# A change to a kernel

A Trainium2 kernel in Tile for eight cores. Each change is traced through the code before it is run; then its result is given, and at the end why.

## The inputs

From the reference program:

~~~python
kernel_name = 'mk_xattn_ffn_d1_seqx_r8_72af74'
~~~

The reference program's inputs, by name, type and shape, before any split over the cores:

~~~text
x: bfloat16 [4, 512, 128]
ctx_1024: bfloat16 [4, 77, 128]
L0_xattn_Wq: bfloat16 [128, 128]
L0_xattn_Wk: bfloat16 [128, 128]
L0_xattn_Wv: bfloat16 [128, 128]
L0_xattn_gru_wih: bfloat16 [384, 128]
L0_xattn_gru_whh: bfloat16 [384, 128]
L0_xattn_gru_bih: bfloat16 [384]
L0_xattn_gru_bhh: bfloat16 [384]
L0_xattn_slot_norm_w: bfloat16 [128]
L0_xattn_input_norm_w: bfloat16 [128]
L0_ffn_Wg: bfloat16 [128, 8]
L0_ffn_Wu: bfloat16 [8, 128, 256]
L0_ffn_Wd: bfloat16 [8, 256, 128]
L0_ffn_W1: bfloat16 [128, 256]
L0_ffn_W2: bfloat16 [256, 128]
~~~

## The kernel

This version passes the check below.

~~~python
import concourse.bass as bass
import concourse.tile as tile
from concourse import mybir
from concourse.libnrt import (
    PhysicalAddress,
    get_dma_mask_from_physical,
    logical_to_physical_core_id,
)
from concourse.masks import make_identity
F32 = mybir.dt.float32
BF = mybir.dt.bfloat16
ALU = mybir.AluOpType
ACTF = mybir.ActivationFunctionType
AX = mybir.AxisListType
ENG = mybir.EngineType
P = 128
D = 128
M = 77
H = 256
E = 8
SCALE = D ** -0.5
EPS_HI, EPS_LO = 9.98377799987793e-07, 1.622538547962904e-09
LN_SCALE = -0.5 * 4.852030263919617
LN_SET = "natural_log_exp_and_others"
TANH_SET = "exp_and_others"
GELU_SET = "gelu_and_others"
def input_shard_spec():
    return {
        "x": (("core_a", "core_b"), "hbm", None),
        "ctx_1024": (("core_a", "core_b"), None, None),
    }
def route(arm, rank, n, skew=False):
    base = arm.logical - arm.logical % 8
    dst = logical_to_physical_core_id(base + rank, arm.node_id_4, trn_type="TRN2")
    mask = get_dma_mask_from_physical(int(arm) % 128, dst)
    got = [e for e in range(16) if mask >> e & 1]
    got = got[-n:] if skew else got[:n]
    assert len(got) == n
    return PhysicalAddress.from_phys(dst).pnc, sum(1 << e for e in got)
def kernel(tc: tile.TileContext, ins: dict, outs: list) -> None:
    nc = tc.nc
    ins = {k: v[:] for k, v in ins.items()}
    x = ins["x"]
    ctx = ins["ctx_1024"]
    out = outs[0][:]
    V, S, G, T = nc.vector, nc.scalar, nc.gpsimd, nc.tensor
    from contextlib import ExitStack
    es = ExitStack()
    with es:
        es.enter_context(tc.manual_schedule(engines={ENG.PE, ENG.Activation, ENG.DVE, ENG.SP}))
        cst = es.enter_context(tc.sbuf_pool(name="cst", bufs=1))
        wk = es.enter_context(tc.sbuf_pool(name="wk", bufs=2))
        xt = cst.tile([P, 2, D], BF, name="xt")
        ctx_sb = cst.tile([M, D], BF, name="ctx_sb")
        wk_ = cst.tile([P, D], BF, name="wk_")
        wq_ = cst.tile([P, D], BF, name="wq_")
        wv_ = cst.tile([P, D], BF, name="wv_")
        wih = cst.tile([P, 3, D], BF, name="wih")
        whh = cst.tile([P, 3, D], BF, name="whh")
        brow = cst.tile([2, 3, D], BF, name="brow")
        bhn = cst.tile([P, 1], BF, name="bhn")
        wn0 = cst.tile([P, 1], BF, name="wn0")
        wn1 = cst.tile([P, 1], BF, name="wn1")
        wg = cst.tile([P, E], BF, name="wg")
        wu = cst.tile([P, E + 1, 2 * D], BF, name="wu")
        wd = cst.tile([P, E + 1, 2, D], BF, name="wd")
        nc.sync.dma_start(out=xt[:], in_=x[0].rearrange("(t p) d -> p t d", t=2))
        S.dma_start(out=wq_[:], in_=ins["L0_xattn_Wq"])
        nc.sync.dma_start(out=wk_[:], in_=ins["L0_xattn_Wk"])
        nc.sync.dma_start(out=wn1[:], in_=ins["L0_xattn_input_norm_w"].rearrange("(d o) -> d o", o=1))
        S.dma_start(out=ctx_sb[:], in_=ctx[0])
        nc.sync.dma_start(out=wn0[:], in_=ins["L0_xattn_slot_norm_w"].rearrange("(d o) -> d o", o=1))
        nc.sync.dma_start(out=wih[:], in_=ins["L0_xattn_gru_wih"].rearrange("(c p) d -> p c d", p=P))
        nc.sync.dma_start(out=wv_[:], in_=ins["L0_xattn_Wv"])
        nc.sync.dma_start(out=whh[:], in_=ins["L0_xattn_gru_whh"].rearrange("(c p) d -> p c d", p=P))
        nc.sync.dma_start(out=brow[0:1], in_=ins["L0_xattn_gru_bih"].rearrange("(o c d) -> o c d", o=1, c=3))
        nc.sync.dma_start(out=brow[1:2], in_=ins["L0_xattn_gru_bhh"].rearrange("(o c d) -> o c d", o=1, c=3))
        nc.sync.dma_start(out=bhn[:], in_=ins["L0_xattn_gru_bhh"][2 * D : 3 * D].rearrange("(d o) -> d o", o=1))
        nc.sync.dma_start(out=wg[:], in_=ins["L0_ffn_Wg"])
        def load_ffn():
            V.memset(wu[:, 0, 0:2], 0.0)
            nc.sync.dma_start(out=wu[:, 0:E], in_=ins["L0_ffn_Wu"].rearrange("e d f -> d e f"))
            nc.sync.dma_start(out=wu[:, E], in_=ins["L0_ffn_W1"])
            nc.sync.dma_start(out=wd[:, 0:E], in_=ins["L0_ffn_Wd"].rearrange("e (p c) d -> p e c d", c=2))
            nc.sync.dma_start(out=wd[:, E], in_=ins["L0_ffn_W2"].rearrange("(p c) d -> p c d", c=2))
        S.preload_act_table_set(LN_SET)
        idb = cst.tile([P, P], BF, name="idb")
        make_identity(nc, idb[:])
        every = [cst.tile([64, 8, 2, D], BF, name=f"every{t}") for t in range(2)]
        ones = cst.tile([P, P], BF, name="ones")
        V.memset(ones[:], 1.0)
        rcv = cst.tile([M, 6], F32, name="rcv")
        V.memset(rcv[:], 0.0)
        e1 = cst.tile([P, 2], F32, name="e1")
        V.memset(e1[:, 0:1], 1e-11)
        V.memset(e1[:, 1:2], 1e-5)
        eps6 = cst.tile([P, 1], F32, name="eps6")
        V.memset(eps6[:], 1e-6)
        lns = cst.tile([M, 1], F32, name="lns")
        V.memset(lns[:], LN_SCALE)
        invd = cst.tile([P, P], BF, name="invd")
        V.memset(invd[:], 1.0 / D)
        half = cst.tile([2, H], BF, name="half")
        V.memset(half[:], 0.5)
        onr = cst.tile([2, H], BF, name="onr")
        V.memset(onr[:], 1.0)
        cmat = cst.tile([P, P], BF, name="cmat")
        nhalf = cst.tile([P, 2], F32, name="nhalf")
        V.memset(nhalf[:], -0.5)
        epsr = cst.tile([1, P], F32, name="epsr")
        V.memset(epsr[:], 1.0)
        epl = cst.tile([2, M], BF, name="epl")
        V.memset(epl[:], EPS_LO)
        V.memset(epl[0:1], EPS_HI)
        eps2 = cst.tile([1, 2], F32, name="eps2")
        V.memset(eps2[:], 1e-6)
        epsd = cst.tile([2, D], BF, name="epsd")
        V.memset(epsd[:], 3.7103891372680664e-06)
        V.memset(epsd[0:1], 0.0031585693359375)
        snd = cst.tile([M, 6], F32, name="snd")
        for t in range(2):
            G.tensor_copy(every[t][0:1, 0, 0, 0:1], idb[0:1, 0:1])
            G.memset(every[t][:].rearrange("q r u d -> q (r u d)").bitcast(F32), 0.0)
        cc = es.enter_context(
            tc.collective(replica_groups=[list(range(8))], shared_outs=[rcv[:], every[0][:], every[1][:]], sems=8)
        )
        def swap(km, kz):
            n = 2
            for arm in tc.SwitchCoreId([ENG.Pool], n=512):
                pnc, mask = route(arm, (arm.logical % 8) ^ 1, n)
                for k in (km, kz):
                    cc.remote_dma(
                        rcv[:, k : k + 1], snd[:, k : k + 1], remote_sem=cc.sems[k],
                        pid=pnc, routing_id=arm.pa.rid, dma_engine_mask=mask,
                    )
            for k in (km, kz):
                cc.wait_inc(cc.sems[k], n, acquire=[rcv[:, k : k + 1]])
        gmat = cst.tile([P, M], BF, name="gmat")
        vw = cst.tile([M, 3 * D], BF, name="vw")
        whT = cst.tile([P, 3, D], BF, name="whT")
        wiT = cst.tile([P, 3, D], BF, name="wiT")
        bm = cst.tile([P, 3 * D], BF, name="bm")
        h16 = cst.tile([P, H], BF, name="h16")
        hhf = cst.tile([P, H], BF, name="hhf")
        xT = cst.tile([P, H], BF, name="xT")
        zh = cst.tile([P, H], BF, name="zh")
        p16 = cst.tile([P, H], BF, name="p16")
        rsc = cst.tile([M, 1], F32, name="rsc")
        rss = cst.tile([M, 1], F32, name="rss")
        ctxs = cst.tile([M, D], BF, name="ctxs")
        ctxT2 = cst.tile([P, M], BF, name="ctxT2")
        wgf = cst.tile([P, E], F32, name="wgf")
        bhh_n = cst.tile([P, 1], F32, name="bhh_n")
        sl = [slice(t * P, (t + 1) * P) for t in range(2)]
        def reorder(dst, src):
            V.tensor_copy(
                dst[:].rearrange("p (t u q) -> p t u q", t=2, u=2),
                src[:].rearrange("p (t q u) -> p t u q", t=2, u=2),
            )
        ps1_cm = tc.psum_pool(name="ps1", bufs=1)
        ps1 = ps1_cm.__enter__()
        def bank(tag, shape, dt=F32):
            return ps1.tile(shape, dt, name="ps_" + tag, tag=tag)
        wide = ones[:].rearrange("p (o d) -> p o d", o=1).broadcast_to([P, 4, P])
        def warm(n, cut=4):
            for k in range(n):
                m = cut if k == n - 1 else 4
                T.matmul(idle[:, 0:m], ones[:], wide[:, 0:m], start=True, stop=True)
        idle = bank("c", [P, 4, P])
        warm(6)
        ap = bank("r1", [P, D])
        T.matmul(ap[:], wk_[:], wq_[:], start=True, stop=True)
        st = cst.tile([P, 2, 6], F32, name="st")
        ag = cst.tile([P, 2, 2], F32, name="ag")
        for t in range(2):
            V.bn_stats(st[:, t], xt[:, t])
        for t in range(2):
            V.bn_aggr(ag[:, t], st[:, t])
        lva = cst.tile([P, 2, 2], F32, name="lva")
        vr = cst.tile([P, 2, 2], F32, name="vr")
        S.activation(lva[:, 0], ag[:, :, 1], ACTF.Ln, scale=1.0 + 1e-6, bias=e1[:, 0:1])
        S.activation(vr[:, 0], lva[:, 0], ACTF.Exp, scale=-0.5)
        aT = cst.tile([P, D], BF, name="aT")
        V.tensor_copy(aT[:], ap[:])
        wn1f = cst.tile([P, 1], F32, name="wn1f")
        V.tensor_copy(wn1f[:], wn1[:])
        ctp = bank("r0", [P, M], BF)
        T.transpose(ctp[:], ctx_sb[:], idb[0:M, 0:M])
        warm(1)
        ctxT = cst.tile([P, M], BF, name="ctxT")
        S.activation(ctxT[:], ctp[:], ACTF.Copy, scale=wn1f[:])
        gp = bank("x0", [P, M])
        T.matmul(gp[:], aT[:], ctxT[:], start=True, stop=True)
        sn = cst.tile([P, 2, D], BF, name="sn")
        snT = cst.tile([P, H], BF, name="snT")
        snp = bank("x1", [P, H], BF)
        for t in range(2):
            V.tensor_scalar(sn[:, t], xt[:, t], ag[:, t, 0:1], vr[:, 0, t : t + 1], ALU.subtract, ALU.mult)
            T.transpose(snp[:, sl[t]], sn[:, t], idb[:])
        warm(1)
        V.tensor_scalar(gmat[:], gp[:], wn0[:], None, ALU.mult)
        reorder(snT, snp)
        wTp = bank("z", [P, 3, D], BF)
        for c in range(3):
            T.transpose(wTp[:, c], wih[:, c], idb[:])
        sraw = bank("s", [M, H])
        T.matmul(sraw[:], gmat[:], snT[:], start=True, stop=True)
        warm(1)
        h0 = cst.tile([P, 2, D], BF, name="h0")
        hp = bank("b", [P, H], BF)
        junk = wk.tile([M, D], F32, name="junk")
        cms = wk.tile([M, 1], F32, name="cms")
        lrc = wk.tile([M, 1], F32, name="lrc")
        S.activation(lva[:, 1], ag[:, :, 1], ACTF.Ln, bias=e1[:, 1:2])
        S.activation(vr[:, 1], lva[:, 1], ACTF.Exp, scale=-0.5)
        S.activation(junk[:], ctx_sb[:], ACTF.Square, accum_out=cms[:])
        S.activation(lrc[:], cms[:], ACTF.Ln, scale=1.0 / D, bias=eps6[0:M])
        S.activation(rss[:], lrc[:], ACTF.Exp, scale=-0.5, bias=lns[:])
        S.activation(wiT[:, 0:2], wTp[:, 0:2], ACTF.Copy, scale=0.5)
        S.copy(wiT[:, 2], wTp[:, 2])
        S.activation(rsc[:], lrc[:], ACTF.Exp, scale=-0.5)
        for t in range(2):
            V.tensor_scalar(h0[:, t], xt[:, t], ag[:, t, 0:1], vr[:, 1, t : t + 1], ALU.subtract, ALU.mult)
        bp = bank("r1", [P, 3 * D])
        T.matmul(bp[:], wv_[:], wiT[:].rearrange("p c d -> p (c d)"), start=True, stop=True)
        for it in range(3):
            last = it == 2
            km, kz = 2 * it, 2 * it + 1
            nmx = snd[:, km : km + 1]
            zz = snd[:, kz : kz + 1]
            ee = wk.tile([M, H], BF, name="ee")
            if it == 0:
                nm0 = wk.tile([M, 1], F32, name="nm0")
                V.tensor_reduce(nm0[:], sraw[:], AX.X, ALU.max, negate=True)
                V.tensor_scalar(nmx, nm0[:], rss[:], None, ALU.mult)
                V.tensor_copy(bm[:], bp[:])
                S.activation(ee[:], sraw[:], ACTF.Exp, bias=nmx, scale=rss[:], accum_out=zz)
            else:
                lms = wk.tile([M, H], F32, name="lms")
                rsb = wk.tile([M, H], F32, name="rsb")
                ssn = wk.tile([M, H], F32, name="ssn")
                mx = wk.tile([M, 2], F32, name="mx")
                for t in range(2):
                    S.activation(lms[:, sl[t]], msb[t][:], ACTF.Ln)
                for t in range(2):
                    S.activation(rsb[:, sl[t]], lms[:, sl[t]], ACTF.Exp, scale=-0.5)
                    V.tensor_tensor_reduce(
                        ssn[:, sl[t]], sraw[:, sl[t]], rsb[:, sl[t]], 1.0, -3.0e38, ALU.mult, ALU.max, mx[:, t : t + 1]
                    )
                V.tensor_scalar(nmx, mx[:, 0:1], mx[:, 1:2], -1.0, ALU.max, ALU.mult)
                S.activation(ee[:], ssn[:], ACTF.Exp, bias=nmx, accum_out=zz)
            swap(km, kz)
            if it == 0:
                for t in range(2):
                    T.transpose(hp[:, sl[t]], h0[:, t], idb[:])
                wTp2 = bank("x0", [P, 3, D], BF)
                for c in range(3):
                    T.transpose(wTp2[:, c], whh[:, c], idb[:])
                warm(2)
                vp = bank("r0", [M, 3 * D])
                T.matmul(vp[:], ctxT[:], bm[:], start=True, stop=True)
            dm = wk.tile([M, 1], F32, name="dm")
            ff = wk.tile([M, 1], F32, name="ff")
            V.tensor_scalar(dm[:], nmx, rcv[:, km : km + 1], 80.0, ALU.subtract, ALU.min)
            S.activation(ff[:], dm[:], ACTF.Exp)
            if it == 0:
                reorder(h16, hp)
                S.activation(vw[:], vp[:], ACTF.Copy, scale=rsc[:])
            zhp = bank("z", [P, 2, H])
            zp, hnp = zhp[:, 0], zhp[:, 1]
            xps, rps = [None, None], [None, None]
            def reset_bias(t):
                rps[t] = bank(f"r{t}", [P, P])
                T.matmul(rps[t][:], brow[:, 0], half[:, 0:P], start=True, stop=False)
            def reset_state(t):
                T.matmul(rps[t][:], whT[:, 0], h16[:, sl[t]], start=False, stop=True)
            def new_bias(t):
                xps[t] = bank(f"x{t}", [P, P])
                T.matmul(xps[t][:], brow[0:1, 2], onr[0:1, 0:P], start=True, stop=True)
            def update_bias():
                T.matmul(zp, brow[:, 1], half[:], start=True, stop=True, skip_group_check=True)
            def update_state():
                T.matmul(zp, whT[:, 1], h16[:], start=False, stop=True, skip_group_check=True)
            def new_half():
                for t in range(2):
                    T.matmul(xps[t][:], idb[:], hns[:, sl[t]], start=False, stop=True, skip_group_check=True)
            def new_state():
                T.matmul(hnp, whT[:, 2], h16[:], start=it > 0, stop=True, skip_group_check=True)
            rpb = bank("b", [P, 2 * P])
            rp = rpb[:, 0:2]
            def sums_floor():
                T.matmul(rp, epsr[:], eps2[:], start=True, stop=True)
            if it == 0:
                update_bias()
                new_bias(1)
                reset_bias(1)
                sums_floor()
            else:
                new_state()
                update_bias()
                update_state()
                new_bias(0)
                new_bias(1)
                for t in range(2):
                    reset_bias(t)
                    reset_state(t)
                warm(4)
                sums_floor()
            hns = wk.tile([P, H], BF, name="hns")
            if it > 0:
                V.tensor_scalar(hhf[:], h16[:], 0.5, None, ALU.mult)
            S.preload_act_table_set(TANH_SET)
            zt = wk.tile([M, 1], F32, name="zt")
            V.scalar_tensor_tensor(zt[:], rcv[:, kz : kz + 1], ff[:], zz, ALU.mult, ALU.add)
            w16 = wk.tile([M, 1], BF, name="w16")
            with nc.allow_low_precision(reason="matmul operand"):
                V.reciprocal(w16[:], zt[:])
            if it == 0:
                V.tensor_scalar(whT[:], wTp2[:], 0.5, None, ALU.mult)
                load_ffn()
                V.tensor_scalar(bhh_n[:], bhn[:], 0.5, None, ALU.mult)
            for t in range(2):
                T.matmul(rp[:, t : t + 1], ee[:, sl[t]], w16[:], start=False, stop=True, skip_group_check=True)
            if it == 0:
                update_state()
                reset_state(1)
            else:
                warm(1)
            vwz = wk.tile([M, 3 * D], BF, name="vwz")
            if it > 0:
                V.tensor_scalar(vwz[:], vw[:], w16[:], None, ALU.mult)
            rr = wk.tile([P, 2], BF, name="rr")
            with nc.allow_low_precision(reason="matmul operand"):
                V.reciprocal(rr[:], rp)
            if it == 0:
                V.tensor_scalar(vwz[:], vw[:], w16[:], None, ALU.mult)
                V.tensor_scalar(ctxs[:], ctx_sb[:], rss[:], None, ALU.mult)
            else:
                V.tensor_scalar(hns[:], hnp, bhh_n[:], None, ALU.add)
            rrb = [rpb[0:M, P : 2 * P], bank("s", [M, P])[:]]
            for t in range(2):
                T.matmul(rrb[t], rr[:, t : t + 1].broadcast_to([P, M]), idb[:], start=True, stop=True, skip_group_check=True)
            if it == 0:
                reset_bias(0)
                reset_state(0)
                new_state()
            else:
                warm(2, cut=3)
            pp = wk.tile([M, H], BF, name="pp")
            tr = wk.tile([P, H], BF, name="tr")
            t1 = wk.tile([P, H], BF, name="t1")
            nn = wk.tile([P, H], BF, name="nn")
            tz = wk.tile([P, H], BF, name="tz")
            def new_update(t):
                T.matmul(xps[t][:], vwz[:, 2 * D : 3 * D], pp[:, sl[t]], start=False, stop=True, skip_group_check=True)
            for t in range(2):
                V.tensor_tensor(pp[:, sl[t]], ee[:, sl[t]], rrb[t], ALU.mult)
                T.matmul(rps[t][:], vwz[:, 0:D], pp[:, sl[t]], start=False, stop=True, skip_group_check=True)
                if it > 0:
                    new_update(t)
            if it == 0:
                new_bias(0)
                for t in range(2):
                    new_update(t)
            if it == 0:
                V.tensor_scalar(hns[:], hnp, bhh_n[:], None, ALU.add)
            T.matmul(zp, vwz[:, D : 2 * D], pp[:], start=False, stop=True, skip_group_check=True)
            new_half()
            for t in range(2):
                S.activation(tr[:, sl[t]], rps[t][:], ACTF.Tanh)
                V.tensor_tensor(t1[:, sl[t]], tr[:, sl[t]], hns[:, sl[t]], ALU.mult)
            if it == 0:
                ctp2 = bank("r1", [P, M], BF)
                T.transpose(ctp2[:], ctxs[:], idb[0:M, 0:M])
                V.tensor_scalar(hhf[:], h16[:], 0.5, None, ALU.mult)
                V.tensor_scalar(ctxT2[:], ctp2[:], wn1f[:], None, ALU.mult)
            for t in range(2):
                T.matmul(xps[t][:], idb[:], t1[:, sl[t]], start=False, stop=True, skip_group_check=True)
            if last:
                x2t = [bank("s", [P, D]), bank("b", [P, D])]
                for t in range(2):
                    T.matmul(x2t[t][:], onr[:, 0:P], epsd[:], start=True, stop=False)
                for t in range(2):
                    T.matmul(x2t[t][:], xT[:, sl[t]], cmat[:], start=False, stop=False)
            if it == 0:
                gp2 = bank("r0", [P, M])
                T.matmul(gp2[:], aT[:], ctxT2[:], start=True, stop=True)
            if it == 1:
                xp = bank("r0", [P, H], BF)
                for t in range(2):
                    T.transpose(xp[:, sl[t]], xt[:, t], idb[:])
            if not last:
                msb = [bank("b", [M, P]), bank("r1", [M, P])]
                for t in range(2):
                    T.matmul(msb[t][:], epl[:], onr[:, 0:P], start=True, stop=False)
            if not last:
                warm(3)
            S.activation(tz[:], zp, ACTF.Tanh)
            for t in range(2):
                S.activation(nn[:, sl[t]], xps[t][:], ACTF.Tanh)
            zc = wk.tile([P, H], BF, name="zc")
            V.tensor_scalar(zc[:], tz[:], -0.5, 0.5, ALU.mult, ALU.add)
            if not last:
                V.scalar_tensor_tensor(zh[:], tz[:], 1.0, hhf[:], ALU.add, ALU.mult)
                S.preload_act_table_set(LN_SET)
                sq = wk.tile([P, H], BF, name="sq")
                sraw = bank("s", [M, H])
                V.tensor_tensor(p16[:, sl[0]], nn[:, sl[0]], zc[:, sl[0]], ALU.mult)
                V.tensor_tensor(p16[:, sl[1]], nn[:, sl[1]], zc[:, sl[1]], ALU.mult)
                for t in range(2):
                    V.tensor_tensor(h16[:, sl[t]], p16[:, sl[t]], zh[:, sl[t]], ALU.add)
                for t in range(2):
                    V.tensor_tensor(sq[:, sl[t]], h16[:, sl[t]], h16[:, sl[t]], ALU.mult)
                    T.matmul(msb[t][:], invd[:, 0:M], sq[:, sl[t]], start=False, stop=True)
                if it == 0:
                    V.tensor_scalar(gmat[:], gp2[:], wn0[:], None, ALU.mult)
                T.matmul(sraw[:], gmat[:], h16[:], start=True, stop=True)
                if it == 1:
                    reorder(xT, xp)
                if it == 0:
                    V.tensor_scalar(cmat[:], idb[:], 1.0 / D, None, ALU.subtract)
                    V.tensor_copy(wgf[:], wg[:])
        y16 = [cst.tile([P, D], BF, name=f"y16_{t}") for t in range(2)]
        xh16 = cst.tile([P, H], BF, name="xh16")
        x2f = cst.tile([P, H], F32, name="x2f")
        sq2 = cst.tile([P, D], BF, name="sq2")
        vs2 = cst.tile([P, 2], F32, name="vs2")
        rs2 = cst.tile([P, 2], F32, name="rs2")
        rs16 = cst.tile([P, 2], BF, name="rs16")
        cw = cst.tile([P, 2, E], F32, name="cw")
        x2c = [bank("r0", [P, P]), bank("r1", [P, P])]
        def center(t, src, done=False):
            T.matmul(x2t[t][:], src[:, sl[t]], cmat[:], start=False, stop=done)
            T.matmul(x2c[t][:], cmat[:], src[:, sl[t]], start=False, stop=done)
        for t in range(2):
            T.matmul(x2c[t][:], cmat[:], xT[:, sl[t]], start=True, stop=False)
        for t in range(2):
            V.scalar_tensor_tensor(zh[:, sl[t]], tz[:, sl[t]], 1.0, hhf[:, sl[t]], ALU.add, ALU.mult)
            V.tensor_tensor(p16[:, sl[t]], nn[:, sl[t]], zc[:, sl[t]], ALU.mult)
            center(t, zh)
            center(t, p16, done=True)
        warm(1)
        for t in range(2):
            S.activation(sq2[:], x2t[t][:], ACTF.Square, scale=D ** -0.5, accum_out=vs2[:, t : t + 1])
            G.tensor_tensor(rs16[:, t : t + 1], vs2[:, t : t + 1], nhalf[:, 0:1], ALU.pow)
        S.preload_act_table_set(GELU_SET)
        for t in range(2):
            V.tensor_copy(x2f[:, sl[t]], x2c[t][:])
        lg = [bank("z", [P, E]), bank("s", [P, E])]
        m8 = cst.tile([P, 2, 8], F32, name="m8")
        ms = cst.tile([P, 2], F32, name="ms")
        ga = cst.tile([P, 2, E], F32, name="ga")
        th = cst.tile([P, 2, E], F32, name="th")
        mk = cst.tile([P, 2, E], F32, name="mk")
        rb2 = [bank("x0", [P, P]), bank("x1", [P, P])]
        for t in range(2):
            T.matmul(lg[t][:], x2f[:, sl[t]], wgf[:], start=True, stop=True)
            T.matmul(rb2[t][:], rs16[:, t : t + 1].broadcast_to([P, P]), idb[:], start=True, stop=True)
            if t == 0:
                warm(1)
        hl = cst.tile([P, H], BF, name="hl")
        res = cst.tile([P, H], BF, name="res")
        V.tensor_tensor(hl[:], p16[:], zh[:], ALU.add)
        V.tensor_tensor(res[:], hl[:], xT[:], ALU.add)
        def norm(t):
            V.tensor_tensor(xh16[:, sl[t]], x2f[:, sl[t]], rb2[t][:], ALU.mult)
        def middle(t):
            V.tensor_scalar(ms[:, t : t + 1], m8[:, t, 0:1], m8[:, t, 1:2], -0.5, ALU.add, ALU.mult)
        V.max(m8[:, 0], lg[0][:])
        norm(0)
        V.max(m8[:, 1], lg[1][:])
        middle(0)
        norm(1)
        middle(1)
        V.tensor_copy(rs2[:], rs16[:])
        for t in range(2):
            V.tensor_scalar(ga[:, t], lg[t][:], ms[:, t : t + 1], rs2[:, t : t + 1], ALU.add, ALU.mult)
        for t in range(2):
            V.tensor_scalar(mk[:, t], lg[t][:], m8[:, t, 1:2], 0.5, ALU.is_ge, ALU.mult)
        ps1_cm.__exit__(None, None, None)
        groups = [
            [(0, E)], [(0, 0), (0, 1)], [(0, 2), (1, E)], [(0, 3), (0, 4)], [(0, 5), (0, 6)],
            [(0, 7), (1, 0)], [(1, 1), (1, 2)], [(1, 3), (1, 4)], [(1, 5), (1, 6)], [(1, 7)],
        ]
        with (
            tc.psum_pool(name="ps6", bufs=1, reuse_waits="tile") as ps6,
            tc.psum_pool(name="ps4", bufs=3, reuse_waits="tile") as ps4,
            tc.psum_pool(name="ps5", bufs=4, reuse_waits="tile") as ps5,
        ):
            accs = [[None, None], [None, None]]
            def sum_tile():
                return wk.tile([P, D], F32, name="acc", bufs=24)
            quad = wk.tile([P, 2, D], BF, name="quad")
            extra = sum_tile()
            pairs = ((0, 3), (0, 5), (1, 1), (1, 3), (1, 5))
            ges, wys, late = {}, {}, []
            total = ps6.tile([P, D], F32, name="total")
            def up(g):
                n = len(groups[g])
                hp = ps4.tile([P, 4, P], F32, name="hpre")
                for i, (t, e) in enumerate(groups[g]):
                    for c in range(2):
                        T.matmul(hp[:, 2 * i + c], wu[:, e, c::2], xh16[:, sl[t]], start=True, stop=True)
                ge = wk.tile([P, 4, P], BF, name="ge", bufs=5)
                S.activation(ge[:, 0 : 2 * n], hp[:, 0 : 2 * n], ACTF.Gelu)
                ges[g] = ge
            def into(yp, g, i, e, start, stop):
                for c in range(2):
                    T.matmul(yp, ges[g][:, 2 * i + c], wd[:, e, c], start=start and c == 0, stop=stop and c == 1)
            def down(g):
                t0, e0 = groups[g][0]
                paired = (t0, e0) in pairs
                spare = g + 2 >= len(groups)
                if spare:
                    y2 = ps4.tile([P, 4, P], F32, name="hpre")
                elif paired:
                    y2 = ps5.tile([P, 2, D], F32, name="yp")
                for i, (t, e) in enumerate(groups[g]):
                    if e == E:
                        yp = total[:] if t == 1 else ps5.tile([P, D], F32, name="yp")[:]
                        into(yp, g, i, e, True, False)
                        T.matmul(yp, res[:, sl[t]], idb[:], start=False, stop=True)
                        if t == 0:
                            accs[t][0] = sum_tile()[:]
                            V.tensor_copy(accs[t][0], yp)
                        continue
                    yp = y2[:, i] if paired or spare else ps5.tile([P, D], F32, name="yp")[:]
                    into(yp, g, i, e, True, True)
                    if paired:
                        continue
                    k = 0
                    src, dst = accs[t][k], sum_tile()[:]
                    accs[t][k] = dst
                    if src is None:
                        late.append((dst, yp, cw[:, t, e : e + 1]))
                    else:
                        V.scalar_tensor_tensor(dst, yp, cw[:, t, e : e + 1], src, ALU.mult, ALU.add)
                    if (t, e) == (0, 7):
                        V.tensor_tensor(quad[:], wys[g - 2][:], wys[g - 1][:], ALU.add)
                        G.tensor_tensor(extra[:], quad[:, 0], quad[:, 1], ALU.add)
                if paired:
                    wy = wk.tile([P, 2, D], BF, name=f"wy{t0}", bufs=3)
                    if (t0, e0) == (1, 5):
                        for i in range(2):
                            S.activation(wy[:, i], y2[:, i], ACTF.Copy, scale=cw[:, 1, e0 + i : e0 + i + 1])
                    else:
                        V.tensor_tensor(
                            wy[:], y2[:],
                            cw[:, t0, e0 : e0 + 2].rearrange("p (e o) -> p e o", o=1).broadcast_to([P, 2, D]), ALU.mult,
                        )
                    wys[g] = wy
            def add_pair(g):
                if g in wys and groups[g][0][0] == 1:
                    for i in range(2):
                        T.matmul(total[:], idb[:], wys[g][:, i], start=False, stop=True, skip_group_check=True)
            def finish():
                for arm in tc.SwitchCoreId([ENG.Pool], n=512):
                    me = arm.logical % 8
                    pnc, mask = route(arm, 0, 8, skew=me % 2 == 1)
                    for t in range(2):
                        for u in range(2):
                            cc.remote_dma(
                                every[t][:, me, u], y16[t][u * 64 : u * 64 + 64],
                                remote_sem=cc.sems[6 + t],
                                pid=pnc, routing_id=arm.pa.rid, dma_engine_mask=mask,
                            )
                    if me == 0:
                        for k in range(2):
                            cc.wait_inc(cc.sems[6 + k], 128, acquire=[every[k][:]])
                od = out.rearrange("b (h t q u) d -> q (b h) t (u d)", h=2, t=2, u=2)
                for k in range(2):
                    nc.sync.dma_start(out=od[:, :, k], in_=every[k][:].rearrange("q r u d -> q r (u d)"))
            up(0)
            up(1)
            up(2)
            S.activation(th[:], ga[:], ACTF.Tanh)
            V.scalar_tensor_tensor(cw[:], th[:], 1.0, mk[:], ALU.add, ALU.mult)
            for g in range(len(groups)):
                if g + 3 < len(groups):
                    up(g + 3)
                down(g)
                if g == 7:
                    for dst, yp, w in late:
                        S.activation(dst, yp, ACTF.Copy, scale=w)
                    V.tensor_tensor(y16[0][:], extra[:], accs[0][0], ALU.add)
            for g in range(len(groups)):
                add_pair(g)
            V.tensor_tensor(y16[1][:], accs[1][0], total[:], ALU.add)
            finish()
~~~

## The check

Each version is built for the chip and then run in the instruction-level simulator with its race detector on. The run must end, and the outputs must be finite and agree with the reference within bounds. A version can fail by a data race, a semaphore race, a deadlock, NaN or inf, wrong values, a read of memory that it has not written, or a refusal by the build. The simulator fills memory that was never written with NaN and refuses most reads of bytes that still belong to an earlier tile. Tile gives a tile its slot at its first write; tiles of one tag take their slots in the order in which the code first writes them, while other ready work may be reordered; a deadlock over slots is found when the kernel is built.

## Change 1, to the kernel above

~~~diff
--- before.py
+++ after.py
@@ -198,8 +198,13 @@
             V.tensor_scalar(sn[:, t], xt[:, t], ag[:, t, 0:1], vr[:, 0, t : t + 1], ALU.subtract, ALU.mult)
             T.transpose(snp[:, sl[t]], sn[:, t], idb[:])
         warm(1)
+        S.activation(lva[:, 1], ag[:, :, 1], ACTF.Ln, bias=e1[:, 1:2])
+        S.activation(vr[:, 1], lva[:, 1], ACTF.Exp, scale=-0.5)
+        S.copy(snT[:, sl[0]].rearrange("p (u q) -> p u q", u=2), snp[:, sl[0]].rearrange("p (q u) -> p u q", u=2))
         V.tensor_scalar(gmat[:], gp[:], wn0[:], None, ALU.mult)
-        reorder(snT, snp)
+        V.tensor_copy(
+            snT[:, sl[1]].rearrange("p (u q) -> p u q", u=2), snp[:, sl[1]].rearrange("p (q u) -> p u q", u=2)
+        )
         wTp = bank("z", [P, 3, D], BF)
         for c in range(3):
             T.transpose(wTp[:, c], wih[:, c], idb[:])
@@ -211,8 +216,6 @@
         junk = wk.tile([M, D], F32, name="junk")
         cms = wk.tile([M, 1], F32, name="cms")
         lrc = wk.tile([M, 1], F32, name="lrc")
-        S.activation(lva[:, 1], ag[:, :, 1], ACTF.Ln, bias=e1[:, 1:2])
-        S.activation(vr[:, 1], lva[:, 1], ACTF.Exp, scale=-0.5)
         S.activation(junk[:], ctx_sb[:], ACTF.Square, accum_out=cms[:])
         S.activation(lrc[:], cms[:], ACTF.Ln, scale=1.0 / D, bias=eps6[0:M])
         S.activation(rss[:], lrc[:], ACTF.Exp, scale=-0.5, bias=lns[:])
~~~

### Trace

1. The diff, hunk by hunk.
 - Hunk 1 moves the two activations that write `lva[:, 1]` and `vr[:, 1]` ahead of the `snT` copy. It also replaces `reorder(snT, snp)` by two copies: ScalarE copies `snp[:, sl[0]]` to `snT[:, sl[0]]`, and VectorE copies the `sl[1]` half. `snp` is PSUM tag "x1", [128, 256] BF; `snT` is SBUF BF.
 - Hunk 2 deletes the two activations at their old place, after the `junk`, `cms`, `lrc` declarations.

2. Is the new permutation the same as the old one? `reorder` views the source as "p (t q u) -> p t u q" with t=2, u=2, so q=64: source column t*128 + 2q + u. The destination is "p (t u q)", column t*128 + u*64 + q. The new copy for t=0 takes columns 0..127: "(q u) -> u q" with u=2 gives source 2q+u; destination "(u q)" is u*64+q. For q=0,u=1: source 1, destination 64 in both. For t=1, q=63,u=1: source 128+127=255, destination 128+64+63=255. All 256 columns are written once, 128 by each engine.

3. Are operands legal? `S.copy(out, in)` reads PSUM BF with a step of 2 elements and writes SBUF BF. The Trainium skill's PSUM page lets ScalarE read any dtype at a multiple of its element size; an element starting at 2 bytes past a word is allowed. The write is to SBUF, so the 4-byte PSUM write rule does not apply. Shapes are [128, 2, 64] on both sides. VectorE's copy starts at column 128, byte 256, aligned. The kernel already uses `S.copy(wiT[:, 2], wTp[:, 2])` in the same form.

4. Do two engines now read one bank at once? `snp` occupies one bank: 256 × 2 = 512 bytes padded to 2 KiB. ScalarE reads columns 0..127 and VectorE columns 128..255, in all four quadrants of that bank. The skill says two engines on one bank × quadrant collide, reads against reads included. So something must order these. The language text says the `BankOverlapTracker` serializes any same-bank pair of two engines within a tensor. Both reads are of the one tensor `snp`, so a semaphore wait is placed from the ScalarE copy to the VectorE copy in traced order. The same form already stands in the code: `S.activation(wiT[:, 0:2], wTp...)` is all ScalarE, so it is not an example; `hnp` and `zp` share `zhp`, where `S.activation(tz[:], zp, ...)` and `V.tensor_scalar(hns[:], hnp, ...)` are two engines in one tile, at disjoint columns. That closes on the tracker.

5. Does the order make a cycle? `tc.manual_schedule` lists PE, Activation, DVE, SP, so these queues keep code order. ScalarE: ... `ctxT` copy, `lva[:,1]` Ln, `vr[:,1]` Exp, `S.copy` of snp, then junk Square. The Ln needs `ag`, from `bn_aggr`, and `e1[:, 1:2]`, memset early; both precede. `S.copy` needs the transposes into `snp`, whose inputs `sn[:, t]` need `vr[:, 0]`, written earlier on ScalarE. VectorE: `gmat` needs `gp`, which needs `ctxT`, earlier on ScalarE; then the copy waits for `S.copy`. No later ScalarE instruction is needed by an earlier one.

6. Does the rewrite of `vr[:, 1]` disturb a reader of `vr[:, 0]`? Both are slices of one tile; `sn` reads `vr[:, 0, t:t+1]`, disjoint bytes. Any conservative wait goes to an earlier VectorE instruction. The reader `h0` stands after both hunks and still follows `vr[:, 1]`. `lva[:, 1]` is read only by that Exp.

7. Who reads `snT`? `T.matmul(sraw[:], gmat[:], snT[:], ...)` reads all 256 columns after both copies in code order; Tile tracks two producers, ScalarE and VectorE, and waits for each. `snT` is not written again.

8. Release of tag "x1": its next tile is `new_bias(1)`'s `xps[1]`. The old `snp` now has ScalarE and VectorE readers, and the release depends on all accessors. Both run well before that TensorE write.

9. Activation tables: `LN_SET` is loaded; Ln, Exp and Copy run under it as before, since Copy and Square already stood between Ln and Exp uses. No set switch is added. No semaphore, slot or tile is added, so space is unchanged.

10. Weighing: the values are the same elementwise; the BF to BF copy is exact. The riskiest new access is ScalarE and VectorE both reading the bank of `snp`; it is closed by both being accesses of the one tile `snp`, which the tracker serializes by bank. The forecast is that the version passes.

Verdict before the run: it passes the check (chance of passing: 92 in 100).

### Result

The version passed the check.

## Why change 1 passed

A near version read memory that it had not written, or went out of bounds:

~~~text
concourse.bass_interp.WorkerFailure: Worker process crashed during simulation: 1 (exit code 1), 2 (exit code 1), 3 (exit code 1), 4 (exit code 1), 5 (exit code 1), 6 (exit code 1), 7 (exit code 1), 8 (exit code 1)
Worker 1 raised RuntimeError: Attempt to read data for sbuf tensor snT_225 (id: 62) accessed memory that's partially uninitialized
(The other workers' errors are in this exception's `raised`, and on stderr.)
~~~

From that version to this one:

~~~diff
--- before.py
+++ after.py
@@ -199,4 +199,7 @@
             T.transpose(snp[:, sl[t]], sn[:, t], idb[:])
         warm(1)
+        S.activation(lva[:, 1], ag[:, :, 1], ACTF.Ln, bias=e1[:, 1:2])
+        S.activation(vr[:, 1], lva[:, 1], ACTF.Exp, scale=-0.5)
+        S.copy(snT[:, sl[0]].rearrange("p (u q) -> p u q", u=2), snp[:, sl[0]].rearrange("p (q u) -> p u q", u=2))
         V.tensor_scalar(gmat[:], gp[:], wn0[:], None, ALU.mult)
         V.tensor_copy(
@@ -214,7 +217,4 @@
         cms = wk.tile([M, 1], F32, name="cms")
         lrc = wk.tile([M, 1], F32, name="lrc")
-        S.activation(lva[:, 1], ag[:, :, 1], ACTF.Ln, bias=e1[:, 1:2])
-        S.activation(vr[:, 1], lva[:, 1], ACTF.Exp, scale=-0.5)
-        S.copy(snT[:, sl[0]].rearrange("p (u q) -> p u q", u=2), snp[:, sl[0]].rearrange("p (q u) -> p u q", u=2))
         S.activation(junk[:], ctx_sb[:], ACTF.Square, accum_out=cms[:])
         S.activation(lrc[:], cms[:], ACTF.Ln, scale=1.0 / D, bias=eps6[0:M])
~~~

The rule is Tile's: dependencies are tracked per traced instruction, so a read waits only for writes that the code issues before it. `snT` now has two producers, and its reader `T.matmul(sraw[:], gmat[:], snT[:], start=True, stop=True)` takes all 256 columns.

In this version `S.copy(snT[:, sl[0]]...)` stands directly before the `gmat` line, and the `V.tensor_copy` of `snT[:, sl[1]]` follows it. Both therefore precede the matmul, which waits for ScalarE and VectorE alike.

In the near version the same `S.copy` stood after the declaration of `lrc`, behind that matmul in code order. Only columns 128..255 had an earlier writer, and columns 0..127 were unwritten when the matmul read them. The message, "snT_225 ... partially uninitialized", fits this half-written tile. It does not name the reader, but that `sraw` matmul is the only instruction in the code that reads `snT`.

The two activations on `lva[:, 1]` and `vr[:, 1]` moved too, but they do not touch `snT`; `h0`, which reads `vr[:, 1]`, follows either place. The two engines' reads of the bank of `snp` are ordered by Tile's same-bank serialization within one tensor.

The trace in hindsight. The forecast was right. Step 7 decided it: the matmul "reads all 256 columns after both copies in code order", which is exactly what the near version lacked. Step 10 put the weight on the bank of `snp` instead, a real concern that step 4 had already closed by the tracker, but the near version's run broke on step 7's point. Step 3 says `S.copy(wiT[:, 2], wTp[:, 2])` is "in the same form"; that copy has unit step, while the new source steps 2 elements and splits into [128, 2, 64]. The legality rests on the read rule cited there. The pass shows no fault in the shared-bank reads, but nothing printed says that the simulator checks for such a collision, and no chip run is shown; that point rests on the tracker's serialization.

To carry over. When one producer of a tile is split between two engines, check that every part's write stands in the code before the first instruction that reads the whole tile. Tile adds no wait for a write traced after its reader.
